# A change to a kernel

A Trainium2 kernel in raw Bass. Each change is traced through the code before it is run; then its result is given, and at the end why.

## The inputs

From the reference program:

~~~python
kernel_name = 'mk_adj_resnorm_d4_adj_r2_0249e4'
~~~

The reference program's inputs, by name, type and shape:

~~~text
x: float32 [8, 1024, 128]
adj: float32 [1024, 1024]
L0_gnn_weight: float32 [128, 128]
L0_gnn_bias: float32 [128]
L1_gnn_q: float32 [128, 128]
L1_gnn_k: float32 [128, 128]
L1_gnn_v: float32 [128, 128]
L2_gnn_g_w: float32 [257]
L2_gnn_g_b: float32 []
L2_gnn_weight: float32 [128, 128]
L2_gnn_bias: float32 [128]
L3_gnn_weight: float32 [3, 1, 128, 128]
L3_gnn_bias: float32 [1, 1, 128]
~~~

## The kernel

This version passes the check below. Parts that the changes do not touch are left out, as marked.

~~~python
import concourse.bass as bass
from concourse import mybir
from contextlib import ExitStack
import numpy as np
F32 = mybir.dt.float32
F16 = mybir.dt.float16
U32 = mybir.dt.uint32
ALU = mybir.AluOpType
ACT = mybir.ActivationFunctionType
AX = mybir.AxisListType
B, N, D = 8, 1024, 128
P = 128
C = N // P
HALF = 512
EPS = 1e-5
NORM_FLOOR = 1e-12
MIN_MAX = 1e-30
POW2_MASK = 0x7F800000
X_UP = 16.0
SUM_UP = 4096.0
SJ_UP = 1024.0
W_DOWN = 1.0 / 32
Q_DOWN = 1.0 / 4
ADJ_UP = 256.0
LAP_UP = 64.0
LO_UP = 2048.0
P_UP = 16.0
Y0_DOWN = 1.0 / 1024
Y2_DOWN = 1.0 / 1024
TANH_CAP = 8.0
ROOT, ARG, SHIFT = 5, 6, 7
LN_ARG = 5
LN_LINKS = 6
END_PARTS = ((0, 6), (6, 8))
END = 4
L2_LINKS = 4
V_CHUNKS = 5
AVW = 130
RING = 4
AHEAD = 3
class Count:
    def __init__(self, eng, sem, b, per):
        self.eng, self.sem, self.base, self.per, self.n = eng, sem, b * per, per, 0
    def mark(self, ins):
        ins.then_inc(self.sem, 1)
        self.n += 1
    def wait(self):
        self.eng.wait_ge(self.sem, self.base + self.n)
    def link(self, ins):
        self.mark(ins)
        self.wait()
    def end(self):
        assert self.n == self.per, (self.n, self.per)
class Stage:
    def __init__(self, x3, xq, gr, pq, u, outb, acc):
        self.x3, self.xq, self.gr, self.pq, self.u, self.outb, self.acc = x3, xq, gr, pq, u, outb, acc
def adj_resnorm(nc, x, adj, w0, b0, q, k, v, gw, gb, w2, b2, w3, b3, out):
    ctx = ExitStack()
    with ctx:
        def sb(name, shape, dt=F32):
            return ctx.enter_context(nc.sbuf_tensor(name, shape, dt))
        def ps(name, shape):
            return ctx.enter_context(nc.psum_tensor(name, shape, F32))
        def sem(name):
            return ctx.enter_context(nc.semaphore(name))
        adjT = sb("adjT", [P, C, N])
        a_hi = sb("a_hi", [P, C, N], F16)
        a_lo = sb("a_lo", [P, C, N], F16)
        lap = sb("lap", [P, 2, C, N], F16)
        adj_rows = lap[:].rearrange("p a c n -> p (a c n)").bitcast(F32).rearrange("p (c n) -> p c n", c=C)
        ident = sb("ident", [P, P])
        ident_up = sb("ident_up", [P, P], F16)
        ones = sb("ones", [P, P])
        w2_sb = sb("w2_sb", [P, D])
        w0s, ms, vs, w2s = (sb(n_, [P, 2, D], F16) for n_ in ("w0s", "ms", "vs", "w2s"))
        w3s = sb("w3s", [P, 3, 2, D], F16)
        wjp = sb("wjp", [P, 4])
        b0_bc, b2_bc, b3_bc, wj_bc, wi_bc = (sb(n_, [P, D]) for n_ in ("b0_bc", "b2_bc", "b3_bc", "wj_bc", "wi_bc"))
        wr_gb = sb("wr_gb", [P, 2])
        wmax, wpow, winv = (sb(n_, [P, 5]) for n_ in ("wmax", "wpow", "winv"))
        coef = sb("coef", [P, 8])
        c_w0, c_tanh, c_v, c_l2, c_u, c_o = (coef[:, j:j + 1] for j in range(6))
        deg, dis = sb("deg", [P, C]), sb("dis", [P, C])
        x0 = sb("x0", [P, C, D])
        xmax, xpow, xinv, c_y0 = (sb(n_, [P, 1]) for n_ in ("xmax", "xpow", "xinv", "c_y0"))
        x0s = sb("x0s", [P, 2, C, D], F16)
        yT = sb("yT", [P, 2, N], F16)
        x1 = sb("x1", [P, C, D])
        x1T = sb("x1T", [P, 2, N], F16)
        gr = sb("gr", [P, 2, N], F16)
        vhi = sb("vhi", [P, C, AVW], F16)
        vlo = sb("vlo", [P, C, D], F16)
        vhs = sb("vhs", [P, C, AVW], F16)
        att = sb("att", [P, RING, N])
        p_hi, p_lo = sb("p_hi", [P, RING, N], F16), sb("p_lo", [P, RING, N], F16)
        x2 = sb("x2", [P, C, D])
        w0_sb, q_sb, k_sb, v_sb, qT, kT, m_sb = (x2[:, j] for j in range(7))
        x2s = sb("x2s", [P, 2, C, D], F16)
# ... lines 99 to 101 left out
        tmp = sb("tmp", [P, C, D])
# ... lines 103 to 106 left out
        w3_sb, w3c = x3[:, 0:3], x3[:, 3:6]
        xq = sb("xq", [P, 2, N], F16)
        pq = sb("pq", [P, C, D])
        u = sb("u", [P, C, D])
        outb = sb("outb", [P, C, D])
        stats = sb("stats", [P, 5, C, 2, 3])
        pair = sb("pair", [P, C, 2])
        minus_half = sb("minus_half", [P, C])
        small = sb("small", [P, 5, 8, C])
        rsum, rinv = sb("rsum", [P, 9]), sb("rinv", [P, C])
        junk = att[:].rearrange("p r n -> p (r n)").bitcast(F16)
        dis_bc = pq[:].rearrange("p c d -> p (c d)")
        lap_f = u[:].rearrange("p c d -> p (c d)")
        lap_g = outb[:].rearrange("p c d -> p (c d)")
        r0 = ps("r0", [P, N])
        r1 = ps("r1", [P, N])
        av = ps("av", [P, 3, HALF])
        m7 = ps("m7", [P, HALF])
        r2 = av[:].rearrange("p a n -> p (a n)")[:, 0:N]
        def cd(ap):
            return ap.rearrange("p (c d) -> p c d", c=C)
        z_all = Stage(x3, xq, gr, pq, u, outb, r0)
        z_end = Stage(cd(att[:, 0]), x1T, p_hi[:, 0:2], cd(att[:, 1]), cd(att[:, 2]), cd(att[:, 3]), r1)
        names = ("w_in wq_in x_in ident_ok const_ok qk_t qk_c m_cp m_mm w_max w_sum w_red w_ok wj_c "
                 "tr adj_hi adj_cp adj_lo deg_ok diag_ok dbc_mm lap_st lap_hi lap_lo "
                 "norm_r dis_ok x_max x_sum x_st x_hi x_lo "
                 "y0_mm y0_hi y0_lo p0_mm e0_c e0 x1t_mm x1t_hi x1t_lo g_mm g_hi g_lo v_mm v_hi v_s v_lo "
                 "s_mm th ex pm ph pl av_mm e1a e1a_c x2_hi sj_c e1b "
                 "xx_mm xb_c xb_ok y2_mm y2_hi y2_lo rr_mm p2_mm l2_c x3t_mm x3t_hi x3t_lo "
                 "r_mm r_hi r_lo p_mm p_cp u_mm u_ok t_mm q_ok q_hi q_lo o_mm fa f_c stored").split()
        names += [f"ln{k_}{end}" for k_ in range(4) for end in ("", "_r", "_v", "_a")]
        S = {n_: sem(n_) for n_ in names}
        adj_in = [sem(f"adj_in{c}") for c in range(C)]
        block = ctx.enter_context(nc.Block())
        def half(h):
            return slice(h * HALF, (h + 1) * HALF)
        def chunk(c):
            return slice(c * P, (c + 1) * P)
        def half_chunks(h):
            return slice(h * C // 2, (h + 1) * C // 2)
        def is_first(i, n):
            return isinstance(i, int) and i == n
        def iterations(eng, body):
            body(-1, True, False, False, False)
            body(0, True, True, False, False)
            body(1, True, True, True, False)
            body(2, True, True, True, True)
            with eng.Fori(3, B - 1) as i:
                body(i, True, True, True, True)
            body(B - 1, False, True, True, True)
        x_v = x.rearrange("b (c p) d -> b p c d", p=P)
        @block.sync
        def _(sp):
            sp.dma_start(x0[:], x_v[0]).then_inc(S["x_in"], 16)
            adj_v = adj.rearrange("(c p) m -> c p m", p=P)
            for c in range(C):
                sp.dma_start(adj_rows[:, c, :], adj_v[c]).then_inc(adj_in[c], 16)
                if c == 1:
                    for dst, src in ((b0_bc[:], b0), (b2_bc[:], b2), (b3_bc[:], b3.rearrange("a b d -> (a b d)")),
                                     (wj_bc[:], gw[0:D]), (wi_bc[:], gw[D:2 * D]),
                                     (wr_gb[:, 0:1], gw[2 * D:2 * D + 1]), (wr_gb[:, 1:2], gb)):
                        sp.dma_start(dst, src.partition_broadcast(P)).then_inc(S["w_in"], 16)
            out_v = out.rearrange("b (c p) d -> b p c d", p=P)
            def body(i, nxt, cur, prev, last):
                if nxt and cur:
                    sp.wait_ge(S["e0"], i + 1)
                    sp.dma_start(x0[:], x_v[i + 1]).then_inc(S["x_in"], 16)
                if last:
                    sp.wait_ge(S["ln3_a"], i - 1)
                    sp.dma_start(out_v[i - 2], outb[:]).then_inc(S["stored"], 16)
# ... lines 177 to 179 left out
            for h, (first, end) in enumerate(END_PARTS):
                sp.wait_ge(S["ln3_v"], h + 1)
                sp.wait_ge(S["ln3_a"], B + h)
                sp.dma_start(out_v[B - 1][:, first:end], z_end.outb[:, first:end]).then_inc(S["stored"], 16)
            sp.wait_ge(S["stored"], 16 * (B + 1))
        @block.gpsimd
        def _(pool):
# ... lines 187 to 191 left out
            pool.wait_ge(S["ident_ok"], 3)
            def inverse_root(dst, src):
                return nc.gpsimd.tensor_tensor(dst, src, minus_half[:], ALU.pow)
            def norm_root(k_, b):
                pool.wait_ge(S[f"ln{k_}"], LN_LINKS * b + LN_ARG)
                inverse_root(small[:, k_, ROOT], small[:, k_, ARG]).then_inc(S[f"ln{k_}_r"], 1)
            def body(i, nxt, cur, prev, last):
                if is_first(i, B - 1):
                    return
                if prev:
                    norm_root(2, i - 1)
                if last:
                    norm_root(3, i - 2)
                if is_first(i, -1):
                    pool.wait_ge(S["deg_ok"], C)
                    inverse_root(dis[:], deg[:]).then_inc(S["dis_ok"], 1)
                if nxt:
                    pool.wait_ge(S["e0_c"], 8 * (i + 2))
                    inverse_root(small[:, 4, ROOT], small[:, 4, ARG]).then_inc(S["norm_r"], 1)
                if nxt:
                    norm_root(0, i + 1)
                if cur:
                    norm_root(1, i)
# ... lines 215 to 217 left out
            norm_root(1, B - 1)
            norm_root(2, B - 1)
            norm_root(3, B - 2)
            for h, part in enumerate(END_PARTS):
                hc = slice(*part)
                pool.wait_ge(S["ln3"], LN_LINKS * (B - 1) + LN_ARG * (h + 1))
                nc.gpsimd.tensor_tensor(small[:, END, ROOT, hc], small[:, END, ARG, hc], minus_half[:, hc],
                                        ALU.pow).then_inc(S["ln3_r"], 1)
        @block.scalar
        def _(act):
            for dst, src in ((q_sb, q), (k_sb, k)):
                act.dma_start(dst, src).then_inc(S["wq_in"], 16)
            for dst, src in ((w0_sb, w0), (v_sb, v), (w2_sb[:], w2)):
                act.dma_start(dst, src).then_inc(S["w_in"], 16)
            act.dma_start(w3_sb, w3.rearrange("k o c d -> c (k o) d")).then_inc(S["w_in"], 16)
            def copy(dst, src, scale=1.0, **more):
                return nc.scalar.activation(dst, src, ACT.Copy, scale=scale, **more)
            def x0_hi(b):
                act.wait_ge(S["x_st"], 5 * (b + 1))
                copy(x0s[:, 0], x0[:], xinv[:]).then_inc(S["x_hi"], 1)
            x0_hi(0)
            for c in range(C):
                act.wait_ge(S["tr"], c + 1)
                src = cd((r0[:], r2)[c % 2])
                copy(a_hi[:, :, chunk(c)], src, ADJ_UP).then_inc(S["adj_hi"], 1)
                copy(adjT[:, :, chunk(c)], src, LO_UP * P_UP).then_inc(S["adj_cp"], 1)
            def degrees(first, last_):
                for c in range(first, last_):
                    copy(junk[:, c * N:(c + 1) * N], adj_rows[:, c, :], accum_out=deg[:, c:c + 1]).then_inc(S["deg_ok"], 1)
            def lap_hi_part(*rows):
                for c in rows:
                    act.wait_ge(S["lap_st"], 2 * (c + 1))
                    copy(lap[:, 0, c, :], (lap_f, lap_g)[c % 2]).then_inc(S["lap_hi"], 1)
            def norm(k_, b, t, first):
                act.wait_ge(S[f"ln{k_}"], LN_LINKS * (b + 1))
                for j in range(first, C):
                    l_ = nc.scalar.activation(t[:, j], t[:, j], ACT.Identity, scale=small[:, k_, ROOT, j:j + 1],
                                              bias=small[:, k_, SHIFT, j:j + 1])
                l_.then_inc(S[f"ln{k_}_a"], 1)
            def copy_x2(b):
                act.wait_ge(S["ln1_v"], b + 1)
                act.wait_ge(S["ln1_a"], b + 1)
                if not is_first(b, 0):
                    act.wait_ge(S["y2_mm"], 2 * b)
                copy(x2s[:, 0], x2[:], X_UP).then_inc(S["x2_hi"], 1)
            def y2_hi(b, h):
                act.wait_ge(S["y2_mm"], 2 * b + h + 1)
                copy(yT[:, 0, half(h)], m7[:], Y2_DOWN).then_inc(S["y2_hi"], 1)
            def x3t_hi(z, b, h):
                act.wait_ge(S["x3t_mm"], 2 * b + h + 1)
                copy(z.xq[:, 0, half(h)], z.acc[:, half(h)], X_UP).then_inc(S["x3t_hi"], 1)
            def r_hi(z, b, h):
                act.wait_ge(S["r_mm"], 2 * b + h + 1)
                copy(z.gr[:, 0, half(h)], r2[:, half(h)], W_DOWN).then_inc(S["r_hi"], 1)
            def p_copy(z, b):
                act.wait_ge(S["p_mm"], b + 1)
                copy(z.pq[:], cd(z.acc[:]), W_DOWN * Q_DOWN).then_inc(S["p_cp"], 1)
            def q_hi(z, b, h):
                act.wait_ge(S["q_ok"], 2 * b + h + 1)
                if h == 0:
                    act.wait_ge(S["u_mm"], b + 1)
                copy(cd(z.xq[:, 0])[:, half_chunks(h)], z.pq[:, half_chunks(h)]).then_inc(S["q_hi"], 1)
            def body(i, nxt, cur, prev, last):
                t8 = i * C
                def y2_half(h):
                    if h == 0:
                        act.wait_ge(S["p0_mm"], 2 * (i + 1))
                    y2_hi(i - 1, h)
                def y0_half(h):
                    act.wait_ge(S["y0_mm"], 2 * (i + 1) + h + 1)
                    if prev and h == 0:
                        act.wait_ge(S["p2_mm"], i)
                    copy(yT[:, 0, half(h)], m7[:] if is_first(i, 0) else r1[:, half(h)], Y0_DOWN).then_inc(S["y0_hi"], 1)
                def p_hi_part(t):
                    act.wait_ge(S["pm"], t8 + t + 1)
                    if not (is_first(i, 0) and t < RING):
                        act.wait_ge(S["av_mm"], t8 + t - RING + 1)
                    s = t % RING
                    copy(p_hi[:, s], att[:, s], 1.0 / LO_UP).then_inc(S["ph"], 1)
                if cur:
                    for t in range(C):
# ... lines 299 to 341 left out
                if prev:
# ... lines 343 to 350 left out
                    if is_first(i, 1):
                        act.wait_ge(S["lap_st"], 2 * C)
                    p_copy(z_all, i - 1)
                if last:
# ... lines 355 to 357 left out
                if nxt:
                    norm(0, i + 1, x1, V_CHUNKS)
                    for h in range(2):
                        act.wait_ge(S["x1t_mm"], 2 * (i + 1) + h + 1)
                        copy(x1T[:, 0, half(h)], r1[:, half(h)], X_UP).then_inc(S["x1t_hi"], 1)
                if is_first(i, -1):
                    lap_hi_part(0)
# ... lines 365 to 368 left out
                if nxt:
                    for h in range(2):
                        act.wait_ge(S["g_mm"], 2 * (i + 1) + h + 1)
                        if prev and h == 0:
                            act.wait_ge(S["t_mm"], 2 * i)
                        copy(gr[:, 0, half(h)], r2[:, half(h)], W_DOWN).then_inc(S["g_hi"], 1)
                    for h in range(2):
                        act.wait_ge(S["v_mm"], 2 * (i + 1) + h + 1)
                        if cur and h == 0:
                            act.wait_ge(S["av_mm"], C * (i + 1))
                        copy(vhi[:, half_chunks(h), 0:D], cd(r1[:])[:, half_chunks(h)], W_DOWN).then_inc(S["v_hi"], 1)
                    act.wait_ge(S["v_hi"], 2 * (i + 2))
                    copy(vhs[:, :, 0:D], vhi[:, :, 0:D], 1.0 / LO_UP).then_inc(S["v_s"], 1)
                if is_first(i, -1):
                    lap_hi_part(1)
# ... lines 384 to 419 left out
        def _(dve):
            tt = nc.vector.tensor_tensor
            ts = nc.vector.tensor_scalar
            stt = nc.vector.scalar_tensor_tensor
            def row(ap, n=C):
                return ap.unsqueeze(1).to_broadcast([P, n, D])
            def chunk_stats(k_, src, chunks=range(C)):
                for j in chunks:
                    l_ = nc.vector.bn_stats(stats[:, k_, j].rearrange("p a k -> p (a k)"), src[:, j])
                return l_
            def ln_stats(k_, b, src):
                chunk_stats(k_, src).then_inc(S[f"ln{k_}"], 1)
            def ln_arg(k_, b, cs=slice(0, C), at=None, before=0):
                ch = Count(dve, S[f"ln{k_}"], b, LN_ARG)
                ch.base, ch.n = LN_LINKS * b + before, 1
# ... lines 435 to 445 left out
                ch.end()
            def ln_begin(k_, b, src):
                ln_stats(k_, b, src)
                ln_arg(k_, b)
            def ln_shift(k_, b):
                dve.wait_ge(S[f"ln{k_}_r"], b + 1)
                sm = small[:, k_]
                tt(sm[:, SHIFT], sm[:, 4], sm[:, ROOT], ALU.mult).then_inc(S[f"ln{k_}"], 1)
            def ln_norm(k_, b, t):
                dve.wait_ge(S[f"ln{k_}"], LN_LINKS * (b + 1))
                sm = small[:, k_]
                for j in range(V_CHUNKS):
                    l_ = ts(t[:, j], t[:, j], sm[:, ROOT, j:j + 1], sm[:, SHIFT, j:j + 1], ALU.mult, ALU.add)
                l_.then_inc(S[f"ln{k_}_v"], 1)
            nc.vector.memset(ones[:], 1.0)
            nc.vector.memset(one_sj[:, :, 0:1], 1.0)
            nc.vector.memset(vhi[:, :, D:D + 1], 1.0)
            nc.vector.memset(vhs[:, :, D:D + 1], 1.0 / LO_UP).then_inc(S["const_ok"], 1)
            def x0_max(b):
                dve.wait_ge(S["x_in"], 16 * (b + 1))
                nc.vector.tensor_reduce(xmax[:], x0[:].rearrange("p c d -> p (c d)"), AX.X, ALU.max,
                                        apply_absolute_value=True).then_inc(S["x_max"], 1)
            def x0_scale_read(b):
                dve.wait_ge(S["x_sum"], b + 1)
                ts(xpow[:], m7[:, 4:5], MIN_MAX, None, ALU.max).then_inc(S["x_st"], 1)
            def x0_scales(b):
                ch = Count(dve, S["x_st"], b, 5)
                ch.n = 1
                ch.wait()
                ch.link(ts(xpow[:].bitcast(U32), xpow[:].bitcast(U32), POW2_MASK, None, ALU.bitwise_and))
                ch.link(nc.vector.reciprocal(xinv[:], xpow[:]))
                ch.mark(ts(c_y0[:], xpow[:], 1.0 / SUM_UP, None, ALU.mult))
                ch.mark(ts(xinv[:], xinv[:], SUM_UP, None, ALU.mult))
                ch.end()
            def x0_lo(b):
                dve.wait_ge(S["x_hi"], b + 1)
                stt(x0s[:, 1], x0[:], xinv[:], x0s[:, 0], ALU.mult, ALU.subtract).then_inc(S["x_lo"], 1)
            x0_max(0)
            x0_scale_read(0)
            x0_scales(0)
            dve.wait_ge(S["qk_t"], 1)
            nc.vector.tensor_copy(qT, m7[:, 0:P])
            nc.vector.tensor_copy(kT, m7[:, P:2 * P]).then_inc(S["qk_c"], 1)
            x0_lo(0)
            dve.wait_ge(S["m_mm"], 1)
            nc.vector.tensor_copy(m_sb, m7[:, 2 * P:3 * P]).then_inc(S["m_cp"], 1)
            def weights_max():
                dve.wait_ge(S["w_in"], 16 * 11)
                tt(w3c[:, 2], w3_sb[:, 0], w3_sb[:, 2], ALU.subtract)
                nc.vector.tensor_copy(w3c[:, 0], w3_sb[:, 2])
                nc.vector.tensor_copy(w3c[:, 1], w3_sb[:, 1]).then_inc(S["m_cp"], 1)
                dve.wait_ge(S["m_cp"], 2)
                for j, w in enumerate((w0_sb, m_sb, v_sb, w2_sb[:], w3c.rearrange("p k d -> p (k d)"))):
                    nc.vector.tensor_reduce(wmax[:, j:j + 1], w, AX.X, ALU.max,
                                            apply_absolute_value=True).then_inc(S["w_max"], 1)
            def weights():
                ch = Count(dve, S["wj_c"], 0, 6)
# ... lines 503 to 505 left out
                ts(wjp[:, 3:4], wjp[:, 1:2], 1.0 / (X_UP * SJ_UP), None, ALU.mult)
                ch.link(nc.vector.reciprocal(wjp[:, 2:3], wjp[:, 1:2]))
                ch.link(ts(wjp[:, 2:3], wjp[:, 2:3], SJ_UP, None, ALU.mult))
                ch.link(ts(wj_bc[:], wj_bc[:], wjp[:, 2:3], None, ALU.mult))
                ch.end()
                dve.wait_ge(S["w_sum"], 1)
                ch = Count(dve, S["w_red"], 0, 12)
                ch.link(ts(wpow[:], m7[:, 3 * P:3 * P + 5], MIN_MAX, None, ALU.max))
                ch.link(ts(wpow[:].bitcast(U32), wpow[:].bitcast(U32), POW2_MASK, None, ALU.bitwise_and))
                ch.link(nc.vector.reciprocal(winv[:], wpow[:]))
                ch.link(ts(winv[:], winv[:], SUM_UP, None, ALU.mult))
                parts = ((w0_sb, w0s[:, 0], w0s[:, 1]), (m_sb, ms[:, 0], ms[:, 1]),
                         (v_sb, vs[:, 0], vs[:, 1]), (w2_sb[:], w2s[:, 0], w2s[:, 1]),
                         (w3c, w3s[:, :, 0], w3s[:, :, 1]))
                for j, (w, hi, lo) in enumerate(parts):
                    ch.link(ts(hi, w, winv[:, j:j + 1], None, ALU.mult))
                    l_ = stt(lo, w, winv[:, j:j + 1], hi, ALU.mult, ALU.subtract)
                ch.mark(l_)
                xw = X_UP * SUM_UP
                ts(c_w0, wpow[:, 0:1], 1.0 / (ADJ_UP * Y0_DOWN * SUM_UP), None, ALU.mult)
                ts(c_tanh, wpow[:, 1:2], 1.0 / (X_UP * xw * W_DOWN * float(np.sqrt(float(D))) * TANH_CAP), None, ALU.mult)
                ts(c_v, wpow[:, 2:3], 1.0 / (xw * W_DOWN), None, ALU.mult)
                ts(c_u, wpow[:, 4:5], 1.0 / xw, None, ALU.mult)
                ts(c_o, wpow[:, 4:5], 1.0 / (xw * W_DOWN * Q_DOWN * LAP_UP), None, ALU.mult)
                ch.link(ts(c_l2, wpow[:, 3:4], 1.0 / (xw * ADJ_UP * Y2_DOWN), None, ALU.mult))
                ch.link(ts(c_l2, c_l2, wr_gb[:, 0:1], None, ALU.mult))
                ch.end()
            for c in range(C):
                dve.wait_ge(S["adj_cp"], c + 1)
                stt(a_lo[:, :, chunk(c)], adjT[:, :, chunk(c)], ADJ_UP / (LO_UP * P_UP), a_hi[:, :, chunk(c)],
                    ALU.mult, ALU.subtract).then_inc(S["adj_lo"], 1)
                if c == C // 2:
                    weights_max()
                if c == 0:
                    dve.wait_ge(S["ident_ok"], 3)
                    ts(ident_up[:], ident[:], ADJ_UP, None, ALU.mult).then_inc(S["adj_lo"], 1)
            weights()
            def lap_row(*rows):
                for c in rows:
                    f = (lap_f, lap_g)[c % 2]
                    if c >= 2:
                        dve.wait_ge(S["lap_lo"], c - 1)
                    stt(f, adjT[:, c, :], dis[:, c:c + 1], dis_bc, ALU.mult, ALU.mult).then_inc(S["lap_st"], 1)
                    dve.wait_ge(S["lap_st"], 2 * c + 1)
                    stt(f[:, chunk(c)], ident[:], LAP_UP, f[:, chunk(c)], ALU.mult, ALU.add).then_inc(S["lap_st"], 1)
            def lap_lo_part(*rows):
                for c in rows:
                    dve.wait_ge(S["lap_hi"], c + 1)
                    tt(lap[:, 1, c, :], (lap_f, lap_g)[c % 2], lap[:, 0, c, :], ALU.subtract).then_inc(S["lap_lo"], 1)
            def split_lo(dst, src, scale, hi, name, count):
                dve.wait_ge(S[name + "_hi"], count)
                stt(dst, src, scale, hi, ALU.mult, ALU.subtract).then_inc(S[name + "_lo"], 1)
            def y2_lo(b, h):
                split_lo(yT[:, 1, half(h)], m7[:], Y2_DOWN, yT[:, 0, half(h)], "y2", 2 * b + h + 1)
            def sums_read(b, src):
                dve.wait_ge(S["xx_mm"], b + 1)
                nc.vector.tensor_copy(xs[:, 0:3], src[:, 0:3]).then_inc(S["xb_c"], 1)
            def sums(b):
                ch = Count(dve, S["xb_c"], b, 2)
                ch.n = 1
                ch.wait()
                ts(xb[:, 0], xs[:, 0:1].to_broadcast([P, P]), 1.0 / X_UP, None, ALU.mult)
                ch.link(tt(xs[:, 3:4], xs[:, 1:2], xs[:, 2:3], ALU.add))
                ch.end()
                ts(xb[:, 1], xs[:, 3:4].to_broadcast([P, P]), wjp[:, 3:4], None, ALU.mult).then_inc(S["xb_ok"], 1)
            def l2_read(ch, b, src):
                dve.wait_ge(S["rr_mm"], b + 1)
                nc.vector.tensor_copy(tmp[:, 0], src[:, 0:P])
                ch.mark(tt(r2b[:], src[:, P:2 * P], b2_bc[:], ALU.add))
            def l2_rank_one(ch, z):
                ch.wait()
                for j in range(C):
                    l_ = stt(z.x3[:, j], tmp[:, 0], sig[:, j:j + 1], x2[:, j], ALU.mult, ALU.add)
                ch.mark(l_)
            def l2_row(ch, z):
                ch.wait()
                ch.link(tt(z.x3[:], z.x3[:], row(r2b[:]), ALU.add))
            def l2_end(ch, z, b):
                dve.wait_ge(S["p2_mm"], b + 1)
                ch.link(stt(z.x3[:], cd(z.acc[:]), c_l2, z.x3[:], ALU.mult, ALU.add))
                ch.end()
            def x3t_lo(z, b, h):
                split_lo(z.xq[:, 1, half(h)], z.acc[:, half(h)], X_UP, z.xq[:, 0, half(h)], "x3t", 2 * b + h + 1)
            def r_lo(z, b, h):
                split_lo(z.gr[:, 1, half(h)], r2[:, half(h)], W_DOWN, z.gr[:, 0, half(h)], "r", 2 * b + h + 1)
            def u_part(z, b):
                dve.wait_ge(S["u_mm"], b + 1)
                stt(z.u[:], cd(r2), c_u, row(b3_bc[:]), ALU.mult, ALU.add).then_inc(S["u_ok"], 1)
            def q_part(z, b, h):
                hc = half_chunks(h)
                dve.wait_ge(S["t_mm"], 2 * b + h + 1)
                dve.wait_ge(S["p_cp"], b + 1)
                stt(z.pq[:, hc], cd(z.acc[:])[:, hc], 2.0 * Q_DOWN / LAP_UP, z.pq[:, hc],
                    ALU.mult, ALU.add).then_inc(S["q_ok"], 1)
            def q_lo(z, b, h):
                hc = half_chunks(h)
                dve.wait_ge(S["q_hi"], 2 * b + h + 1)
                tt(cd(z.xq[:, 1])[:, hc], z.pq[:, hc], cd(z.xq[:, 0])[:, hc], ALU.subtract).then_inc(S["q_lo"], 1)
            def end_sum(b, h):
                hc = half_chunks(h)
                dve.wait_ge(S["o_mm"], 2 * b + h + 1)
                stt(u[:, hc], cd(r0[:])[:, hc], c_o, u[:, hc], ALU.mult, ALU.add).then_inc(S["fa"], 1)
            def row_sums(b):
                ch = Count(dve, S["e1a_c"], b, 2)
                dve.wait_ge(S["av_mm"], C * (b + 1))
                for k_ in range(3):
                    w = min(3, C - 3 * k_)
                    l_ = nc.vector.reciprocal(rsum[:, 3 * k_:3 * k_ + w], av[:, k_, D:D + AVW * (w - 1) + 1:AVW])
                ch.link(l_)
                ch.link(ts(rinv[:], rsum[:, 0:C], c_v, None, ALU.mult))
                ch.end()
            def attention_residual(j):
                o = (j % 3) * AVW
                return stt(x2[:, j], av[:, j // 3, o:o + D], rinv[:, j:j + 1], x1[:, j], ALU.mult, ALU.add)
# ... lines 620 to 634 left out
            def x2_lo(b):
                dve.wait_ge(S["x2_hi"], b + 1)
                stt(x2s[:, 1], x2[:], X_UP, x2s[:, 0], ALU.mult, ALU.subtract).then_inc(S["e1b"], 1)
            def body(i, nxt, cur, prev, last):
                t8 = i * C
                def mask(t):
                    dve.wait_ge(S["ex"], t8 + t + 1)
                    s = t % RING
                    tt(att[:, s], att[:, s], adjT[:, t, :], ALU.mult).then_inc(S["pm"], 1)
                def p_lo_part(t):
                    dve.wait_ge(S["ph"], t8 + t + 1)
                    s = t % RING
                    stt(p_lo[:, s], p_hi[:, s], -LO_UP, att[:, s], ALU.mult, ALU.add).then_inc(S["pl"], 1)
                if prev:
                    l2_ch = Count(dve, S["l2_c"], i - 1, L2_LINKS)
                if cur:
                    sj_ch = Count(dve, S["sj_c"], i, 5)
                def y0_half(h):
                    split_lo(yT[:, 1, half(h)], m7[:] if is_first(i, 0) else r1[:, half(h)], Y0_DOWN, yT[:, 0, half(h)], "y0", 2 * (i + 1) + h + 1)
                def relu_residual():
                    dve.wait_ge(S["fa"], 2 * (i - 1))
                    if not is_first(i, 2):
                        dve.wait_ge(S["stored"], 16 * (i - 2))
                    stt(outb[:], u[:], 0.0, x3[:], ALU.max, ALU.add).then_inc(S["f_c"], 1)
                def finish_stats():
                    dve.wait_ge(S["f_c"], i - 1)
                    ln_stats(3, i - 2, outb)
# ... lines 662 to 743 left out
                    def y_half(h):
                        hc = half_chunks(h)
                        dve.wait_ge(S["p0_mm"], 2 * (i + 1) + h + 1)
                        return stt(x1[:, hc], cd(r1[:])[:, hc], c_y, row(b0_bc[:], C // 2), ALU.mult, ALU.add)
# ... lines 748 to 777 left out
                if is_first(i, -1):
                    dve.wait_ge(S["dis_ok"], 1)
                    for c in range(C):
                        l_ = ts(tmp[:, c], ident[:], dis[:, c:c + 1], None, ALU.mult)
                    l_.then_inc(S["diag_ok"], 1)
                if nxt:
                    dve.wait_ge(S["norm_r"], i + 2)
# ... lines 785 to 793 left out
                if is_first(i, -1):
                    dve.wait_ge(S["dbc_mm"], 1)
                    ts(dis_bc, r0[:], -LAP_UP / (LO_UP * P_UP), None, ALU.mult).then_inc(S["diag_ok"], 1)
                    dve.wait_ge(S["diag_ok"], 2)
                if prev:
                    q_part(z_all, i - 1, 0)
# ... lines 800 to 811 left out
                def x1t_half(h):
                    split_lo(x1T[:, 1, half(h)], r1[:, half(h)], X_UP, x1T[:, 0, half(h)], "x1t", 2 * (i + 1) + h + 1)
# ... lines 814 to 901 left out
            dve.wait_ge(S["stored"], 16 * (B - 2))
            stt(outb[:], u[:], 0.0, x3[:], ALU.max, ALU.add).then_inc(S["f_c"], 1)
            dve.wait_ge(S["f_c"], B - 1)
            ln_begin(3, B - 2, outb)
            ln_shift(3, B - 2)
            z = z_end
            def end_part(h, first, end):
                hc = slice(first, end)
                dve.wait_ge(S["o_mm"], 2 * B - 1 + h)
                stt(z.u[:, hc], cd((r1[:], r2)[h])[:, hc], c_o, z.u[:, hc], ALU.mult, ALU.add).then_inc(S["fa"], 1)
                dve.wait_ge(S["fa"], 2 * B - 1 + h)
                stt(z.outb[:, hc], z.u[:, hc], 0.0, z.x3[:, hc], ALU.max, ALU.add).then_inc(S["f_c"], 1)
                dve.wait_ge(S["f_c"], B + h)
                chunk_stats(END, z.outb, range(first, end)).then_inc(S["ln3"], 1)
                ln_arg(3, B - 1, hc, END, LN_ARG * h)
            def end_norm(h, first, end):
                dve.wait_ge(S["ln3_r"], B + h)
                sm = small[:, END, :, first:end]
                links = LN_LINKS * (B - 1) + 2 * LN_ARG + 1 + h
                tt(sm[:, SHIFT], sm[:, 4], sm[:, ROOT], ALU.mult).then_inc(S["ln3"], 1)
                dve.wait_ge(S["ln3"], links)
                for j in range(first, (first + end) // 2):
                    l_ = ts(z.outb[:, j], z.outb[:, j], small[:, END, ROOT, j:j + 1], small[:, END, SHIFT, j:j + 1],
                            ALU.mult, ALU.add)
                l_.then_inc(S["ln3_v"], 1)
# ... lines 927 to 931 left out
        def _(pe):
            mm = nc.tensor.matmul
            pe.wait_ge(S["x_max"], 1)
            pe.wait_ge(S["const_ok"], 1)
            mm(m7[:, 4:5], ones[:], xmax[:], start=True, stop=True).then_inc(S["x_sum"], 1)
            pe.wait_ge(S["ident_ok"], 3)
            pe.wait_ge(S["wq_in"], 32)
            pe.wait_ge(S["x_st"], 1)
            nc.tensor.transpose(m7[:, 0:P], q_sb, ident[:])
            nc.tensor.transpose(m7[:, P:2 * P], k_sb, ident[:]).then_inc(S["qk_t"], 1)
            def split_product(dst, s_hi, s_lo, m_hi, m_lo, start, stop):
                mm(dst, s_hi, m_hi, start=start, stop=False, skip_group_check=True)
                mm(dst, s_hi, m_lo, start=False, stop=False, skip_group_check=True)
                return mm(dst, s_lo, m_hi, start=False, stop=stop, skip_group_check=True)
            def transpose_half(dst, src, h):
                for j in range(h * C // 2, (h + 1) * C // 2):
                    l_ = nc.tensor.transpose(dst[:, chunk(j)], src[:, j], ident[:])
                return l_
            def project_half(dst, srcT, w_hi, w_lo, h):
                for j in range(h * C // 2, (h + 1) * C // 2):
                    l_ = split_product(dst[:, chunk(j)], srcT[:, 0, chunk(j)], srcT[:, 1, chunk(j)], w_hi, w_lo, True, True)
                return l_
            def project(dst, srcT, w_hi, w_lo):
                project_half(dst, srcT, w_hi, w_lo, 0)
                return project_half(dst, srcT, w_hi, w_lo, 1)
            def apply_laplacian(dst, src, first, last_):
                for j in range(first, last_):
                    for m in range(C):
                        l_ = split_product(dst[:, chunk(j)], lap[:, 0, m, chunk(j)], lap[:, 1, m, chunk(j)],
                                           src[:, 0, chunk(m)], src[:, 1, chunk(m)], m == 0, m == C - 1)
                return l_
            def adj_x0(h, first=0, last_=C, dst=r1, at=None):
                own = [m for m in range(C) if m // (C // 2) == h]
                order = own + [m for m in range(C) if m not in own]
                for n_ in range(first, last_):
                    m = order[n_]
                    l_ = split_product(dst[:, half(h if at is None else at)], x0s[:, 0, m], x0s[:, 1, m], a_hi[:, m, half(h)],
                                       a_lo[:, m, half(h)], n_ == 0, n_ == C - 1)
                    if m in own:
                        for part in range(2):
                            mm(dst[:, chunk(m if at is None else m % (C // 2))], x0s[:, part, m], ident_up[:], start=False, stop=False,
                               skip_group_check=True)
                if last_ == C:
                    l_.then_inc(S["y0_mm"], 1)
            def adj_x2_part(b, part):
                h, m0 = part // 4, 2 * (part % 4)
                if part == 4:
                    pe.wait_ge(S["y2_lo"], 2 * b + 1)
                for m in range(m0, m0 + 2):
                    l_ = split_product(m7[:], x2s[:, 0, m], x2s[:, 1, m], a_hi[:, m, half(h)], a_lo[:, m, half(h)],
                                       m == 0, m == C - 1)
                if part % 4 == 3:
                    l_.then_inc(S["y2_mm"], 1)
            def sum_x2(dst):
                for j in range(C):
                    mm(dst[:, 0:3], x2s[:, 0, j], one_sj[:, j], start=(j == 0), stop=False, skip_group_check=True)
                    l_ = mm(dst[:, 0:2], x2s[:, 1, j], one_sj[:, j, 0:2], start=False, stop=(j == C - 1),
                            skip_group_check=True)
                l_.then_inc(S["xx_mm"], 1)
            def sums_w2(dst, b):
                pe.wait_ge(S["xb_ok"], b + 1)
                mm(dst[:, 0:P], xb[:, 0], w2_sb[:], start=True, stop=True)
                mm(dst[:, P:2 * P], xb[:, 1], w2_sb[:], start=True, stop=True).then_inc(S["rr_mm"], 1)
            for c in range(C):
                pe.wait_ge(adj_in[c], 16)
                if c >= 2:
                    pe.wait_ge(S["adj_cp"], c - 1)
                buf = (r0[:], r2)[c % 2]
                for m in range(C):
                    l_ = nc.tensor.transpose(buf[:, chunk(m)], adj_rows[:, c, chunk(m)], ident[:])
                l_.then_inc(S["tr"], 1)
                if c == 0:
                    pe.wait_ge(S["qk_c"], 1)
                    mm(m7[:, 2 * P:3 * P], qT, kT, start=True, stop=True).then_inc(S["m_mm"], 1)
                if c == C - 1:
                    pe.wait_ge(S["m_cp"], 1)
                    pe.wait_ge(S["w_max"], 5)
                    mm(m7[:, 3 * P:3 * P + 5], ones[:], wmax[:], start=True, stop=True).then_inc(S["w_sum"], 1)
                if c >= C - 3:
                    if c == C - 3:
                        pe.wait_ge(S["x_lo"], 1)
                        pe.wait_ge(S["adj_lo"], 1 + C // 2)
                    adj_x0(0, 2 * (c - C + 3), 2 * (c - C + 4))
            adj_x0(0, C - 2)
            pe.wait_ge(S["adj_lo"], C + 1)
            def body(i, nxt, cur, prev, last):
                t8 = i * C
                def scores(t):
                    if t == 0:
                        pe.wait_ge(S["v_lo"], 2 * (i + 1))
                    elif t == 1:
                        if last:
                            pe.wait_ge(S["fa"], 2 * (i - 1))
                    else:
                        pe.wait_ge(S["th"], t8 + t - 1)
                    dst = (r1, r0)[t % 2]
                    for h in range(2):
                        l_ = split_product(dst[:, half(h)], x1T[:, 0, chunk(t)], x1T[:, 1, chunk(t)],
                                           gr[:, 0, half(h)], gr[:, 1, half(h)], True, True)
                    l_.then_inc(S["s_mm"], 1)
                def attend(t):
                    pe.wait_ge(S["pl"], t8 + t + 1)
                    if t == 0 and not is_first(i, 0):
                        pe.wait_ge(S["e1a"], i)
                    s = t % RING
                    for j in range(C):
                        o = (j % 3) * AVW
                        acc = av[:, j // 3, o:o + D + 1]
                        mm(acc, p_hi[:, s, chunk(j)], vhi[:, t, 0:D + 1], start=(t == 0 and j % 3 == 0), stop=False,
                           skip_group_check=True)
                        mm(acc[:, 0:D], p_hi[:, s, chunk(j)], vlo[:, t, :], start=False, stop=False, skip_group_check=True)
                        l_ = mm(acc, p_lo[:, s, chunk(j)], vhs[:, t, 0:D + 1], start=False, stop=(t == C - 1),
                                skip_group_check=True)
                    l_.then_inc(S["av_mm"], 1)
                def adj_x2(part):
                    if part == 0:
                        pe.wait_ge(S["l2_c"], L2_LINKS * (i - 1) + 1)
                    adj_x2_part(i - 1, part)
                def sums():
                    pe.wait_ge(S["e1b"], i)
                    if last:
                        pe.wait_ge(S["y2_lo"], 2 * (i - 1))
                    sum_x2(m7)
                def y0_early(h, n_):
                    if n_ == 0 and h == 0:
                        pe.wait_ge(S["x_lo"], 2)
                    if n_ == 0 and h == 1:
                        pe.wait_ge(S["y0_lo"], 3)
                    adj_x0(h, n_, n_ + 2, m7, 0)
# ... lines 1061 to 1068 left out
                if nxt and cur:
                    if last:
                        pe.wait_ge(S["y2_lo"], 2 * (i - 1))
                    pe.wait_ge(S["x_max"], i + 2)
                    mm(m7[:, 4:5], ones[:], xmax[:], start=True, stop=True).then_inc(S["x_sum"], 1)
                if prev:
                    sums()
# ... lines 1076 to 1123 left out
                def layer0_half(h):
                    pe.wait_ge(S["y0_lo"], 2 * (i + 1) + h + 1)
                    project_half(r1, yT, w0s[:, 0], w0s[:, 1], h).then_inc(S["p0_mm"], 1)
# ... lines 1127 to 1140 left out
                if prev:
# ... lines 1142 to 1152 left out
                    if is_first(i, 1):
                        pe.wait_ge(S["lap_lo"], C)
                    apply_laplacian(r0, gr, 0, C // 2).then_inc(S["t_mm"], 1)
                    apply_laplacian(r0, gr, C // 2, C - 1)
                if is_first(i, -1):
                    pe.wait_ge(S["diag_ok"], 1)
                    for c in range(C):
                        l_ = mm(r0[:, chunk(c)], ones[:], tmp[:, c], start=True, stop=True)
                    l_.then_inc(S["dbc_mm"], 1)
                if nxt:
                    pe.wait_ge(S["ln0_v"], i + 2)
# ... lines 1164 to 1168 left out
                if nxt:
                    if prev:
                        pe.wait_ge(S["u_ok"], i)
                    for h in range(2):
                        pe.wait_ge(S["x1t_lo"], 2 * (i + 1) + h + 1)
                        split_product(r2[:, half(h)], ms[:, 0], ms[:, 1], x1T[:, 0, half(h)], x1T[:, 1, half(h)],
                                      True, True).then_inc(S["g_mm"], 1)
                    for h in range(2):
                        project_half(r1, x1T, vs[:, 0], vs[:, 1], h).then_inc(S["v_mm"], 1)
# ... lines 1178 to 1181 left out
            def x3_t(z, b):
                pe.wait_ge(S["ln2_v"], b + 1)
                transpose_half(z.acc, z.x3, 0).then_inc(S["x3t_mm"], 1)
                pe.wait_ge(S["ln2_a"], b + 1)
                transpose_half(z.acc, z.x3, 1).then_inc(S["x3t_mm"], 1)
            def r_product(z, b):
                for h in range(2):
                    pe.wait_ge(S["x3t_lo"], 2 * b + h + 1)
                    project_half(r2, z.xq, w3s[:, 0, 0], w3s[:, 0, 1], h).then_inc(S["r_mm"], 1)
            def p_product(z):
                project(z.acc, z.xq, w3s[:, 1, 0], w3s[:, 1, 1]).then_inc(S["p_mm"], 1)
            def u_product(z, b):
                pe.wait_ge(S["r_lo"], 2 * b + 1)
                project_half(r2, z.xq, w3s[:, 2, 0], w3s[:, 2, 1], 0)
                pe.wait_ge(S["r_lo"], 2 * b + 2)
                project_half(r2, z.xq, w3s[:, 2, 0], w3s[:, 2, 1], 1).then_inc(S["u_mm"], 1)
# ... lines 1198 to 1234 left out
            for h, (first, end) in enumerate(END_PARTS):
                if h == 1:
                    pe.wait_ge(S["u_ok"], B)
                apply_laplacian((r1, r2)[h], z_end.xq, first, end).then_inc(S["o_mm"], 1)
_INS = ["x", "adj", "L0_gnn_weight", "L0_gnn_bias", "L1_gnn_q", "L1_gnn_k", "L1_gnn_v", "L2_gnn_g_w", "L2_gnn_g_b",
        "L2_gnn_weight", "L2_gnn_bias", "L3_gnn_weight", "L3_gnn_bias"]
def kernel(**inputs):
# ... lines 1242 to 1247 left out
    for name in _INS:
# ... lines 1249 to 1252 left out
        args.append(nc.dram_tensor(f"in_{name}", a.shape, _mybir.dt.from_np(a.dtype), kind="ExternalInput").ap())
    args.append(nc.dram_tensor("out_0", (B, N, D), _mybir.dt.float32, kind="ExternalOutput").ap())
# ... lines 1255 to 1258 left out
~~~

## The check

Each version is built for the chip and then run in the instruction-level simulator with its race detector on. The run must end, and the outputs must be finite and agree with the reference within bounds. A version can fail by a data race, a semaphore race, a deadlock, NaN or inf, wrong values, a read of memory that it has not written, or a refusal by the build. The simulator fills memory that was never written with NaN and refuses most reads of bytes that still belong to an earlier tile.

## Change 1, to the kernel above

~~~diff
--- before.py
+++ after.py
@@ -64,8 +64,8 @@
         def sem(name):
             return ctx.enter_context(nc.semaphore(name))
         adjT = sb("adjT", [P, C, N])
-        a_hi = sb("a_hi", [P, C, N], F16)
-        a_lo = sb("a_lo", [P, C, N], F16)
+        a_hi = sb("a_hi", [P, C, N + P], F16)
+        a_lo = sb("a_lo", [P, C, N + P], F16)
         lap = sb("lap", [P, 2, C, N], F16)
         adj_rows = lap[:].rearrange("p a c n -> p (a c n)").bitcast(F32).rearrange("p (c n) -> p c n", c=C)
         ident = sb("ident", [P, P])
@@ -128,7 +128,7 @@
         z_all = Stage(x3, xq, gr, pq, u, outb, r0)
         z_end = Stage(cd(att[:, 0]), x1T, p_hi[:, 0:2], cd(att[:, 1]), cd(att[:, 2]), cd(att[:, 3]), r1)
         names = ("w_in wq_in x_in ident_ok const_ok qk_t qk_c m_cp m_mm w_max w_sum w_red w_ok wj_c "
-                 "tr adj_hi adj_cp adj_lo deg_ok diag_ok dbc_mm lap_st lap_hi lap_lo "
+                 "tr adj_hi adj_cp adj_lo loop_c deg_ok diag_ok dbc_mm lap_st lap_hi lap_lo "
                  "norm_r dis_ok x_max x_sum x_st x_hi x_lo "
                  "y0_mm y0_hi y0_lo p0_mm e0_c e0 x1t_mm x1t_hi x1t_lo g_mm g_hi g_lo v_mm v_hi v_s v_lo "
                  "s_mm th ex pm ph pl av_mm e1a e1a_c x2_hi sj_c e1b "
@@ -138,6 +138,14 @@
         S = {n_: sem(n_) for n_ in names}
         adj_in = [sem(f"adj_in{c}") for c in range(C)]
         block = ctx.enter_context(nc.Block())
+        def a_at(m, n):
+            return (n if n <= m else n + 1) * P
+        def a_rows(c):
+            return ((slice(0, c), (c + 1) * P), (slice(c, C), c * P)) if c else ((slice(0, C), 0),)
+        def loop_blocks(a, first, n_):
+            return bass.AP(tensor=a, offset=first * (N + 2 * P) + P, ap=[[C * (N + P), P], [N + 2 * P, n_], [1, P]])
+        def adj_diagonal(first, n_):
+            return bass.AP(tensor=adjT, offset=first * (N + P), ap=[[C * N, P], [N + P, n_], [1, P]])
         def half(h):
             return slice(h * HALF, (h + 1) * HALF)
         def chunk(c):
@@ -239,7 +247,8 @@
             for c in range(C):
                 act.wait_ge(S["tr"], c + 1)
                 src = cd((r0[:], r2)[c % 2])
-                copy(a_hi[:, :, chunk(c)], src, ADJ_UP).then_inc(S["adj_hi"], 1)
+                for rows, at in a_rows(c):
+                    copy(a_hi[:, rows, at:at + P], src[:, rows], ADJ_UP).then_inc(S["adj_hi"], 1)
                 copy(adjT[:, :, chunk(c)], src, LO_UP * P_UP).then_inc(S["adj_cp"], 1)
             def degrees(first, last_):
                 for c in range(first, last_):
@@ -530,10 +539,24 @@
                 ch.link(ts(c_l2, wpow[:, 3:4], 1.0 / (xw * ADJ_UP * Y2_DOWN), None, ALU.mult))
                 ch.link(ts(c_l2, c_l2, wr_gb[:, 0:1], None, ALU.mult))
                 ch.end()
+            def loops(h):
+                dve.wait_ge(S["adj_lo"], 2)
+                ch = Count(dve, S["loop_c"], h, 3)
+                n_ = C // 2
+                ch.link(stt(tmp[:, half_chunks(h)], adj_diagonal(h * n_, n_), ADJ_UP / (LO_UP * P_UP),
+                            ident_up[:].unsqueeze(1).to_broadcast([P, n_, P]), ALU.mult, ALU.add))
+                ch.link(nc.vector.tensor_copy(loop_blocks(a_hi, h * n_, n_), tmp[:, half_chunks(h)]))
+                ch.mark(tt(loop_blocks(a_lo, h * n_, n_), tmp[:, half_chunks(h)], loop_blocks(a_hi, h * n_, n_),
+                           ALU.subtract))
+                ch.end()
             for c in range(C):
                 dve.wait_ge(S["adj_cp"], c + 1)
-                stt(a_lo[:, :, chunk(c)], adjT[:, :, chunk(c)], ADJ_UP / (LO_UP * P_UP), a_hi[:, :, chunk(c)],
-                    ALU.mult, ALU.subtract).then_inc(S["adj_lo"], 1)
+                for rows, at in a_rows(c):
+                    l_ = stt(a_lo[:, rows, at:at + P], adjT[:, rows, chunk(c)], ADJ_UP / (LO_UP * P_UP),
+                             a_hi[:, rows, at:at + P], ALU.mult, ALU.subtract)
+                l_.then_inc(S["adj_lo"], 1)
+                if c % (C // 2) == C // 2 - 1:
+                    loops(c // (C // 2))
                 if c == C // 2:
                     weights_max()
                 if c == 0:
@@ -965,21 +988,33 @@
                 order = own + [m for m in range(C) if m not in own]
                 for n_ in range(first, last_):
                     m = order[n_]
-                    l_ = split_product(dst[:, half(h if at is None else at)], x0s[:, 0, m], x0s[:, 1, m], a_hi[:, m, half(h)],
-                                       a_lo[:, m, half(h)], n_ == 0, n_ == C - 1)
+                    n0, n1 = h * C // 2, (h + 1) * C // 2
+                    d0 = (h if at is None else at) * HALF
                     if m in own:
-                        for part in range(2):
-                            mm(dst[:, chunk(m if at is None else m % (C // 2))], x0s[:, part, m], ident_up[:], start=False, stop=False,
-                               skip_group_check=True)
+                        pieces = [(n0, m, n0 * P)] if m > n0 else []
+                        pieces.append((m, n1, (m + 1) * P))
+                    else:
+                        pieces = [(n0, n1, a_at(m, n0))]
+                    for f_, e_, o_ in pieces:
+                        w_ = (e_ - f_) * P
+                        to = d0 + (f_ - n0) * P
+                        l_ = split_product(dst[:, to:to + w_], x0s[:, 0, m], x0s[:, 1, m], a_hi[:, m, o_:o_ + w_],
+                                           a_lo[:, m, o_:o_ + w_], n_ == 0, n_ == C - 1)
                 if last_ == C:
                     l_.then_inc(S["y0_mm"], 1)
             def adj_x2_part(b, part):
                 h, m0 = part // 4, 2 * (part % 4)
                 if part == 4:
                     pe.wait_ge(S["y2_lo"], 2 * b + 1)
+                n0, n1 = h * C // 2, (h + 1) * C // 2
                 for m in range(m0, m0 + 2):
-                    l_ = split_product(m7[:], x2s[:, 0, m], x2s[:, 1, m], a_hi[:, m, half(h)], a_lo[:, m, half(h)],
-                                       m == 0, m == C - 1)
+                    cut = m + 1 if n0 <= m < n1 - 1 else n1
+                    for f_, e_ in ((n0, cut), (cut, n1)):
+                        if f_ < e_:
+                            w_, o_ = (e_ - f_) * P, a_at(m, f_)
+                            l_ = split_product(m7[:, (f_ - n0) * P:(e_ - n0) * P], x2s[:, 0, m], x2s[:, 1, m],
+                                               a_hi[:, m, o_:o_ + w_], a_lo[:, m, o_:o_ + w_],
+                                               m == 0 and f_ == n0, m == C - 1)
                 if part % 4 == 3:
                     l_.then_inc(S["y2_mm"], 1)
             def sum_x2(dst):
@@ -1010,10 +1045,10 @@
                 if c >= C - 3:
                     if c == C - 3:
                         pe.wait_ge(S["x_lo"], 1)
-                        pe.wait_ge(S["adj_lo"], 1 + C // 2)
+                        pe.wait_ge(S["loop_c"], 3)
                     adj_x0(0, 2 * (c - C + 3), 2 * (c - C + 4))
             adj_x0(0, C - 2)
-            pe.wait_ge(S["adj_lo"], C + 1)
+            pe.wait_ge(S["loop_c"], 6)
             def body(i, nxt, cur, prev, last):
                 t8 = i * C
                 def scores(t):
~~~

### Trace

1. The diff, hunk by hunk.
   - `a_hi` and `a_lo` grow from `[P, C, N]` to `[P, C, N + P]` fp16, so a row is 9216 elements.
   - Semaphore `loop_c` is added.
   - Helpers `a_at`, `a_rows`, `loop_blocks` and `adj_diagonal` are added, the last two as hand-built access patterns.
   - ACT: the `a_hi` copy is cut into one or two row groups, each incrementing `adj_hi`.
   - DVE: `loops(h)` is new and uses `tmp`, `ident_up`, `adjT`, `a_hi`, `a_lo` and `loop_c`. The `a_lo` split is cut the same way, with one `adj_lo` increment per c.
   - PE: `adj_x0` drops the `ident_up` matmuls and reads pieces. `adj_x2_part` reads one or two pieces.
   - PE: two waits move from `adj_lo` to `loop_c`, to 3 and 6.

2. Space. Growth is 2 x 8 x 128 x 2 = 4096 bytes per partition. The new total of printed tensors is as follows.
   - `adjT` 32768, `lap` 32768, `a_hi` and `a_lo` 36864: 102400.
   - `att` 16384, `p_hi` and `p_lo` 16384: 135168.
   - Tensors of 4096: x0, x0s, yT, x1, x1T, gr, x2, x2s, tmp, xq, pq, u, outb are 13, 53248 in all: 188416.
   - `vhi`, `vlo`, `vhs` 6208: 194624.
   - `ident`, `ident_up`, `ones`, `w2_sb` 1792; the five fp16 weight tensors 3584: 200000.
   - The broadcast rows, `coef`, `deg` and the other small ones 2756: 202756.
   - `stats`, `pair`, `minus_half`, `small`, `rsum`, `rinv` 2404: 205160.

   The declarations of `x3`, `xb`, `xs`, `r2b`, `sig` and `one_sj` are left out. By their uses, `x3` is 4096, `xb` 1024 and `r2b` 512, with about 100 for the rest, which gives about 210900. The Trainium skill's SBUF page puts usable space on trn2 at about 208 KiB, or 212992. About 2 KiB stays free, and padding small tensors to 32 bytes costs a few hundred. It fits on that estimate, though the unseen lines keep it from being exact.

3. Layout against the writers. `a_at(m, n)` puts block n of row m at nP for n <= m, else at (n+1)P. Block (m+1)P is therefore free. `a_rows(c)`:
   - c=0 gives rows 0..7 at 0.
   - c=3 gives rows 0..2 at 4P and rows 3..7 at 3P.
   - c=7 gives rows 0..6 at 8P and row 7 at 7P.

   All agree with `a_at`. The slices `src[:, rows]` and `a_hi[:, rows, at:at + P]` have equal shapes.

4. Do the hand-built patterns hit the free blocks? The flat place of block (m+1)P in row m is m(N+P) + (m+1)P = m(N+2P) + P. `loop_blocks` has offset `first * (N + 2 * P) + P` and step N+2P = 1280. At m=7 it reaches 8960+128+127 = 9215, the last element. The partition step `C * (N + P)` is exactly one row, as dim 0 must be. `adj_diagonal` starts block m at m(N+P) = mN + mP, again with a one-row partition step, `C * N`. Every later step stays inside a partition.

5. `loops` by hand. It runs at c=3 (h=0) and c=7 (h=1). `adj_lo` counts 1 after c=0, 2 after `ident_up`, then 5 at c=3. The wait for 2 therefore covers the write of `ident_up`. `Count(..., h, 3)` has base 0 then 3. Links wait for 1 and 2, the mark makes 3, and `end` sees 3 == 3. For h=1 the values are 4, 5, 6. The read-after-write pairs, `tmp` to the copy and to the subtract, and `a_hi` to the subtract, have a wait on the writer's increment.

   The operands are SBUF fp32 and fp16, and the broadcast has the form that `row` uses. All start at partition 0, so no quadrant mismatch arises.

6. Is `adjT` ready there? At c=3 DVE has waited `adj_cp` >= 4, and blocks (m, m) with m 0..3 come from c 0..3. At c=7 the wait is 8. Does ACT writing c=4 clash with `loops(0)`? ACT writes `adjT` chunk 4, while the read covers chunks 0..3. In `a_hi`, ACT's c=4 writes rows 0..3 at 5P and rows 4..7 at 4P, while the loop blocks of rows 0..3 are P..4P in their own rows. These bytes are disjoint. A detector that took strided bounding boxes would already have objected to PE reading `a_hi[:, m, half(0)]` beside ACT's later columns.

7. `tmp`: its next printed writer is `ts(tmp[:, c], ident[:], dis[:, c:c + 1]...)` on DVE, later in the same FIFO, after `weights()` with its many waits and after `dis_ok`. PE reads `tmp` only after `diag_ok`. Could an earlier Pool use in the omitted lines collide? `ident_ok` >= 3 was waited at c=0, and nothing printed on Pool names `tmp`.

8. `adj_x0`, h=0.
   - m=0 is one piece (0,4) at P, width 512: the loop block, then n=1..3 at 2P..4P.
   - m=2: (0,2) at 0, then (2,4) at 3P: the loop block and n=3 at 4P.
   - m=3: (0,3) at 0 and (3,4) at 4P.
   - m=4..7: (0,4) at 0.

   For h=1:
   - m=4 is (4,8) at 5P.
   - m=5 is (4,5) at 4P and (5,8) at 6P.
   - m=7 is (4,7) at 4P and (7,8) at 8P.
   - m=0..3 are at 5P, ending at 9P = 1152.

   Every block is right, and the diagonal is taken once, from the block that includes I. With `at=0`, d0 is 0 and the output lies inside `m7`.

9. Start flags in `adj_x0`: n_==0 is always m=n0, where the first piece is skipped. One matmul of 512 columns carries start, and the bank is wholly written. The last m is never own, so it is also one piece carrying stop. `l_` for `y0_mm` is the last matmul issued, and PE matmuls complete in program order.

10. `adj_x2_part`.
    - h=0, m=0: cut=1, pieces (0,1) at 0 and (1,4) at 2P.
    - m=2: (0,3) at 0 and (3,4) at 4P.
    - m=3: cut=4, one piece at 0.
    - m=5: one piece at 0.
    - h=1, m=0: one piece at 5P.
    - m=6: cut=7, (4,7) at 4P and (7,8) at 8P.

    The loop block is skipped everywhere. The doubt lies at h=0, m=0: does (1,4), with start False, add old `m7` data? The Trainium skill's PSUM page says a first matmul clears the bits of the whole 2 KiB bank, and a later one overwrites where the bit is clear. The (0,1) matmul starts first in the same bank, so columns 128..511 are overwritten, and their second and third products then add. `m == 0 and f_ == n0` keeps a second start from wiping anything, and `skip_group_check=True` is set.

11. Waits on PE. `loop_c` >= 3 comes after the c=0..3 `a_lo` splits on DVE, a strict FIFO, and those follow `adj_cp` >= 4, which follows ACT's `a_hi` copies. `adj_x0(0, ...)` touches only blocks from c 0..3 and loop rows 0..3. `loop_c` >= 6 follows c=7, as `adj_lo` >= 9 did. Nothing in `loops(0)` waits on PE beyond tr 4, and PE waits for `loop_c` >= 3 only at c=5, so no cycle forms. `adj_hi` now reaches 15, but no printed wait uses it.

12. Values. `tmp` = 256(A + I). fp16 hi plus fp16 lo keeps about 22 bits. `x0s` hi and lo both meet the hi part, so only lo x lo is lost, a relative 2^-22. That is close to the old exact identity term.

13. Weighing: indices, flags, counts and orders all agree. The riskiest new access is the start-False (1,4) product into `m7`, closed by the start of the (0,1) product in the same bank. The residual risk is space in the unseen declarations, or an unseen direct use of `a_hi`. The forecast is a pass.

Verdict before the run: it passes the check (chance of passing: 91 in 100).

### Result

The version passed the check. It also gave the right result on a Trainium2 chip.

## Why change 1 passed

A near version failed with a data race:

~~~text
RaceCondition: Single-core race (core 0)
READ(ident_up) without proper synchronization with prior op WRITE(ident_up) which is DVE instruction #16, but this READ is only synchronized with DVE instructions through #12.
Prior Instruction I-1017 : DVE TensorScalarPtr wait:S[ident_ok]>=3 out=[dt.float16@ident_up_set:[[128, 128], [1, 128]]] in=[dt.float32@ident_set:[[128, 128], [1, 128]], 256] op0=AluOpType.mult reverse0=False op1=AluOpType.bypass reverse1=False apply_transpose=False is_tensor_scalar_addr=False is_scalar_tensor_tensor=False is_tensor_tensor_scan=False negate_second_output=False  update:S[adj_lo]++1
[cut]
~~~

From that version to this one:

~~~diff
--- before.py
+++ after.py
@@ -541,4 +541,5 @@
                 ch.end()
             def loops(h):
+                dve.wait_ge(S["adj_lo"], 2)
                 ch = Count(dve, S["loop_c"], h, 3)
                 n_ = C // 2
~~~

The easiest place to break is the new reader of `ident_up` on DVE. At c == 0, `ts(ident_up[:], ident[:], ADJ_UP, None, ALU.mult).then_inc(S["adj_lo"], 1)` writes it. At c == 3, `loops(0)` reads it in the `stt` that fills `tmp`.

In the passing kernel the printed readers of `ident_up` were PE matmuls, guarded by `pe.wait_ge(S["adj_lo"], 1 + C // 2)`, which is 5. The change moves the read onto the writer's own engine, and `dve.wait_ge(S["adj_lo"], 2)` becomes its guard. The c == 0 split makes the count 1 and the `ident_up` write makes it 2, so a count of 2 includes that write.

The near version lacks only this line. Its message names a READ(ident_up) against the `TensorScalarPtr` with `update:S[adj_lo]++1`, DVE instruction #16, while the read was synchronized only through #12. The printed part of the message does not show the reader, but after the change the only printed reader of `ident_up` is the `stt` in `loops`, which `loops(0)` runs first.

The deciding rule is shown by the message: place in one DVE queue does not count as ordering, and the reader needs a wait or an explicit drain that covers the write. The VectorE page agrees that a same-engine read-after-write needs a semaphore. It also measures that one intervening DVE op removes the stale read, and the c == 1, 2 and 3 splits intervene here. Harm on a chip from the near version is therefore doubtful, and not run.

The trace in hindsight. The forecast was right. Step 5 decided it: it counted `adj_lo` as 1, then 2 after `ident_up`, and tied the wait for 2 to that write, which is the edge the near version lacks.

Step 13 ranked the start-False product into `m7` as the riskiest access, but the near run points to the `ident_up` read.

The result settles two open doubts: space in step 2, which rested on guessed sizes for left-out declarations (about 210900 of about 212800 bytes), and the unseen direct uses of `a_hi` raised in step 13. Step 7 rested on left-out Pool lines for `tmp`, and no race was reported there.

To carry over. When a change adds a reader of a buffer on the engine that wrote it, where earlier readers sat on another engine behind a semaphore, check that a wait or an explicit drain on that engine, ahead of the new reader, covers the write.
